# A change to a kernel

A Trainium2 kernel in raw Bass. Each change is traced through the code before it is run; then its result is given, and at the end why.

## The inputs

From the reference program:

~~~python
kernel_name = 'mk_conv_seq_d2_conv_nchw512_r2_78c13a'
~~~

The reference program's inputs, by name, type and shape:

~~~text
x: float32 [2, 256, 32, 32]
L0_conv_bn1_g: float32 [256]
L0_conv_bn1_b: float32 [256]
L0_conv_bn2_g: float32 [256]
L0_conv_bn2_b: float32 [256]
L0_conv_qw: float32 [8, 32, 32]
L0_conv_kw: float32 [8, 32, 32]
L0_conv_vw: float32 [8, 32, 32]
L0_conv_out_w: float32 [256, 256]
L0_conv_out_b: float32 [256]
L0_conv_off_dw_w: float32 [32, 1, 6, 6]
L0_conv_off_dw_b: float32 [32]
L0_conv_off_pw_w: float32 [2, 32]
L0_conv_cpb_w1: float32 [2, 64]
L0_conv_cpb_b1: float32 [64]
L0_conv_cpb_w2: float32 [64, 64]
L0_conv_cpb_b2: float32 [64]
L0_conv_cpb_w3: float32 [64, 1]
L0_conv_cpb_b3: float32 [1]
L0_conv_mlp_w1: float32 [1024, 256]
L0_conv_mlp_b1: float32 [1024]
L0_conv_mlp_w2: float32 [256, 1024]
L0_conv_mlp_b2: float32 [256]
L1_conv_W_qkv: float32 [256, 768]
L1_conv_b_qkv: float32 [768]
L1_conv_W_out: float32 [256, 256]
L1_conv_b_out: float32 [256]
~~~

## The kernel

This version passes the check below. Parts that the changes do not touch are left out, as marked.

~~~python
import concourse.bass as bass
from concourse import mybir
from contextlib import ExitStack
import numpy as np
P = 128
B, C, H, W = 2, 256, 32, 32
N = H * W
CT = C // P
T = B * CT
NH, D = 8, 32
G = B * NH
HP = P // D
KD = 8
J = KD * KD
FT = 4 * C // P
TAPS, STRIDE = 6, 4
PADW, PADR = W + 2, 36
CH = 64
HALF = N // 2
NK = N // P
# ... lines 21 to 32 stand in the diff
WS_POOL = 4
UNITS = 2 * NK
# ... lines 35 to 41 stand in the diff
NVEC = _at
def build(nc, d, out):
    fp32, bf16, fp16, fp32r = mybir.dt.float32, mybir.dt.bfloat16, mybir.dt.float16, mybir.dt.float32r
    i32 = mybir.dt.int32
    ALU, ACT, AX = mybir.AluOpType, mybir.ActivationFunctionType, mybir.AxisListType
    ctx = ExitStack()
    with ctx:
        def sb(name, shape, dt=fp32):
            return ctx.enter_context(nc.sbuf_tensor(name, shape, dt))
        def sem(name):
            return ctx.enter_context(nc.semaphore(name))
# ... lines 53 to 59 stand in the diff
        ident = sb("ident", [P, P])
        gridj = sb("gridj", [2 * G, J])
        gridq = sb("gridq", [2 * G, W])
        X = sb("X", [P, T, N])
        XN = sb("XN", [P, T, N])
        qpad = sb("qpad", [P, T * PADR + 4, PADW])
        qw = sb("qw", [P, CT, P])
        kw = sb("kw", [P, CT, P])
        vw = sb("vw", [P, CT, P])
        outw = sb("outw", [P, CT, C])
        m1 = sb("m1", [P, CT, 4 * C])
        m2 = sb("m2", [P, FT, C])
        late = qpad[:, :, :].rearrange("p a b -> p (a b)")
# ... lines 73 to 76 left out
        conv = sb("conv", [P, T * 9, KD])
        gel = sb("gel", [P, T * 9, KD])
        pwl = sb("pwl", [P, T, 2, G])
        off = sb("off", [2 * G, J])
# ... lines 81 to 105 stand in the diff
        smax, ssum, srec = ([sb(f"{n}{i}", [P, NK]) for i in range(2)] for n in ("smax", "ssum", "srec"))
        pos = BT[0:2 * G, 0:4, :].rearrange("p a b -> p (a b)")
        pp = BT[0:2 * G, 4:8, :].rearrange("p a b -> p (a b)")
        pn = BT[0:2 * G, 8:12, :].rearrange("p a b -> p (a b)")
        s3 = BT[0:2 * G, 12:16, :].rearrange("p a b -> p (a b)")
# ... lines 111 to 113 left out
        prob = [big[:, 10 + i // 2, HALF * (i % 2):HALF * (i % 2 + 1)] for i in range(4)]
        ao = big[:, 2:6, :]
        hm = big[:, 6:10, :].rearrange("p a b -> p (a b)").rearrange("p (f n) -> p f n", f=FT)
        spt = [qpad[:, :, :].rearrange("p a b -> p (a b)")[0:2 * G, N * a:N * (a + 1)].bitcast(bf16) for a in range(3)]
# ... lines 118 to 125 stand in the diff
            return vec[:, a:a + n]
        ld_vec, ld_bd, ld_w1, ld_late, ld_w2 = (sem(x) for x in ("ld_vec", "ld_bd", "ld_w1", "ld_late", "ld_w2"))
        ld_x = [sem(f"ld_x{b}") for b in range(B)]
        cleared = sem("cleared")
        dve_chain = sem("dve_chain")
        scales_ready, xn_ready, q_ready, q_saved = (sem(x) for x in ("scales_ready", "xn_ready", "q_ready", "q_saved"))
        xT_ready, xT_saved, conv_ready, gelu_ready = (sem(x) for x in ("xT_ready", "xT_saved", "conv_ready", "gelu_ready"))
        pwl_ready, pw_ready, off_ready, gxy_ready = (sem(x) for x in ("pwl_ready", "pw_ready", "off_ready", "gxy_ready"))
        grid_out, grid_in, w1p_ready, wl1_ready, wl1_saved = (sem(x) for x in ("grid_out", "grid_in", "w1p_ready", "wl1_ready", "wl1_saved"))
        pn_ready, ln_ready, sparts_ready, s_in = (sem(x) for x in ("pn_ready", "ln_ready", "sparts_ready", "s_in"))
        s_out = [sem(f"s_out{a}") for a in range(3)]
        ws_ready, kv_ready, kv_saved, k_ready, v_ready, k_saved, v_saved = (
# ... lines 138 to 145 stand in the diff
            sem(x) for x in ("shifted", "exped", "normed", "aT_ready", "aT_saved", "o_ready", "o_saved"))
        y_ready, x1_ready, xn2_ready, hid_ready, hid_saved, m_ready, x2_ready = (
            sem(x) for x in ("y_ready", "x1_ready", "xn2_ready", "hid_ready", "hid_saved", "m_ready", "x2_ready"))
        p_ready, f_hi, f_lo = (sem(x) for x in ("p_ready", "f_hi", "f_lo"))
        parts_out = [sem("parts_out0"), sem("parts_out1")]
        rec_done, qw_scaled, kv_cleared = sem("rec_done"), sem("qw_scaled"), sem("kv_cleared")
        vv_ready, vv_saved = sem("vv_ready"), sem("vv_saved")
        st_in = [sem("st_in0"), sem("st_in1")]
        sc_ready, mx_ready, pr_ready, pT_ready, pTh_ready, pTl_ready, oo_ready, oo_saved = (
            sem(x) for x in ("sc_ready", "mx_ready", "pr_ready", "pT_ready", "pTh_ready", "pTl_ready", "oo_ready", "oo_saved"))
        pF_ready, pFh_ready, pFl_ready = sem("pF_ready"), sem("pFh_ready"), sem("pFl_ready")
        v_done = sem("v_done")
        sums_column, o_sum, o_done = sem("sums_column"), sem("o_sum"), sem("o_done")
        rT_ready, rT_saved, fin_ready, fin_saved, stored = (
            sem(x) for x in ("rT_ready", "rT_saved", "fin_ready", "fin_saved", "stored"))
        V = big[:, 0:4, :].rearrange("p a b -> p (a b)").rearrange("p (n j d) -> p n j d", j=NK, n=G)
        V3 = BT[:, 0:13, :].rearrange("p a b -> p (a b)").bitcast(bf16)[:, 0:NK * G * VW].rearrange("p (n j w) -> p n j w", j=NK, n=G)
# ... lines 163 to 169 left out
        part = [[XN[:, 2 * i + a, :].bitcast(fp32r) for a in range(2)] for i in range(2)]
# ... lines 171 to 180 left out
        def _(sp):
            sp.dma_start(vec[:, :], d["vecs"]).then_inc(ld_vec, 16)
            for b in range(B):
                sp.dma_start(X[:, CT * b:CT * (b + 1), :], x_v[:, b]).then_inc(ld_x[b], 16)
            sp.dma_start(ident[:, :], d["ident"]).then_inc(ld_vec, 16)
            sp.dma_start(gridj[:, :], d["gridj"]).then_inc(ld_vec, 16)
            sp.dma_start(gridq[:, :], d["gridq"]).then_inc(ld_vec, 16)
            for h in range(2):
                sp.dma_start(w2[CH * h:CH * (h + 1), :], d["cw2"]).then_inc(ld_w2, 16)
            sp.dma_start(perm[:, :], d["perm"]).then_inc(ld_w2, 16)
            sp.wait_ge(cleared, 3)
            for w, src in ((qw, "qwT"), (kw, "kwT"), (vw, "vwT")):
                for h in range(HP):
                    sp.dma_start(w[D * h:D * (h + 1), :, D * h:D * (h + 1)],
                                 d[src].rearrange("(t h) c o -> h c t o", h=HP)[h]).then_inc(ld_bd, 16)
            sp.wait_ge(gxy_ready, 1)
            sp.dma_start(grid_d, gxy[:, :]).then_inc(grid_out, 16)
# ... lines 198 to 227 stand in the diff
            sp.wait_ge(wl1_saved, 1)
# ... lines 229 to 234 stand in the diff
                for a, ready in enumerate((f_hi, f_lo)):
                    sp.wait_ge(ready, n + 1)
                    sp.dma_start(dst[a, P * t:P * (t + 1), :], part[which][a].bitcast(fp32)).then_inc(parts_out[which], 16)
            def load_head(i, n):
# ... lines 239 to 258 left out
            for n in range(T):
                for hf in range(2):
                    sp.wait_ge(fin_saved, 2 * n + hf + 1)
                    sp.dma_start(out_v[:, n // CT, n % CT, HALF * hf:HALF * (hf + 1)],
                                 X[:, n, HALF * hf:HALF * (hf + 1)]).then_inc(stored, 16)
# ... lines 264 to 281 stand in the diff
                row = PADR * t + 1
                pool.tensor_copy(XN[:, t, :].rearrange("p (a b) -> p a b", b=W), qpad[:, row:row + H, 1:1 + W]).then_inc(q_copied, 1)
# ... lines 284 to 296 stand in the diff
                pool.tensor_tensor(pr, pr, srec[u % 2][:, :].unsqueeze(2).to_broadcast((P, NK, J)), ALU.mult).then_inc(normed, 1)
            pool.wait_ge(ld_late, 16 * 6)
            pool.tensor_scalar(wqkv[:, :, 0:C], wqkv[:, :, 0:C], SCALE, None, ALU.mult).then_inc(qw_scaled, 1)
            pool.tensor_scalar(v("bq", 0, CT), v("bq", 0, CT), SCALE, None, ALU.mult).then_inc(qw_scaled, 1)
            pool.wait_ge(aT_ready, G)
            pool.memset(V3[:, :, :, 3 * D:VW], 1.0 / PSCALE).then_inc(sums_column, 1)
            def low0T(u):
                pool.tensor_tensor(PTL[u % 2][:, 0:HALF], PF[u % 2], PTH[u % 2][:, 0:HALF], ALU.subtract).then_inc(pFl_ready, 1)
            def add_up(u, k):
                pool.wait_ge(oo_saved, UNITS * k + u + 3)
                pool.tensor_tensor(OS[u % 2], O3[u % 2][:, 0:D], O3[u % 2][:, D:2 * D], ALU.add).then_inc(o_sum, 1)
                pool.wait_ge(o_sum, UNITS * k + u + 1)
                pool.tensor_tensor(RES[:, u % NK, 2 * k + u // NK, :], OS[u % 2], O3[u % 2][:, 2 * D:3 * D], ALU.add).then_inc(o_done, 1)
# ... lines 310 to 314 left out
            with pool.Fori(0, G // 2) as k:
                for i in range(UNITS):
                    pool.wait_ge(pFh_ready, UNITS * k + i + 2)
                    low0T(i + 1)
                    if i >= 1:
                        add_up(i - 1, k)
# ... lines 321 to 327 stand in the diff
                act.wait_ge(ld_x[t // CT], 16)
                act.activation(XN[:, t, :], X[:, t, :], ACT.Identity, scale=sc[:, t % CT:t % CT + 1],
                               bias=v("bn1_b", t % CT)).then_inc(xn_ready, 1)
            for r in range(2 * T):
                act.wait_ge(xT_ready, r + 1)
                act.activation(xnT[:, r // 2, HALF * (r % 2):HALF * (r % 2 + 1)], bank(r), ACT.Identity).then_inc(xT_saved, 1)
            act.wait_ge(conv_ready, 1)
            act.activation(gel[:, :, :], conv[:, :, :], ACT.Gelu, bias=v("dw_b")).then_inc(gelu_ready, 1)
            act.wait_ge(pw_ready, 1)
            act.activation(off[:, :], ps[0:2 * G, 0:J], ACT.Tanh).then_inc(off_ready, 1)
            act.wait_ge(pn_ready, 1)
            act.activation(pp, pp, ACT.Ln, bias=1.0).then_inc(ln_ready, 1)
            act.wait_ge(pn_ready, 2)
            act.activation(pn, pn, ACT.Ln, bias=1.0).then_inc(ln_ready, 1)
            act.wait_ge(grid_in, 16)
            for i in range(NK + 1):
                dst, src, pixel = (hx[:, :], gb[:, 0, :], v("px")) if i == 0 else (wsm[:, i - 1, :], gb[:, 1, :], v("py", i - 1))
# ... lines 345 to 350 stand in the diff
            act.wait_ge(kv_cleared, 2)
            for h in range(HP):
                act.activation(ks[D * h:D * (h + 1), :, h, :], bank(2)[D * h:D * (h + 1), 0:T * J].rearrange("p (t j) -> p t j", t=T),
                               ACT.Identity, scale=SCALE).then_inc(k_saved, 1)
            act.wait_ge(v_ready, 1)
            for i in range(2):
                act.activation(vs[J * i:J * (i + 1), :, :, D * i:D * (i + 1)],
# ... lines 358 to 374 stand in the diff
                    act.activation(prob[u % 4], prob[u % 4], ACT.Exp).then_inc(exped, 1)
                if u >= 2:
                    e = u - 2
                    t, i = e // 4, e % 4
# ... lines 379 to 381 left out
                    act.activation(att[t % 2][:, :, :, P * i:P * (i + 1)], bank(2 + e % 2).rearrange("p (h c q) -> p h c q", h=2, c=2),
                                   ACT.Identity).then_inc(aT_saved, 1)
                    if i == 1 and t >= 1:
                        act.wait_ge(o_ready, t)
                        act.activation(ao[:, t - 1, :], bank(4 + 2 * ((t - 1) % 2), 2), ACT.Identity).then_inc(o_saved, 1)
            act.wait_ge(o_ready, T)
            act.activation(ao[:, T - 1, :], bank(4 + 2 * ((T - 1) % 2), 2), ACT.Identity).then_inc(o_saved, 1)
            for n in range(T):
                for ct in range(CT):
                    b, hf = n // 2, n % 2
                    act.wait_ge(x1_ready, CT * n + ct + 1)
                    act.activation(XN[:, CT * b + ct, HALF * hf:HALF * (hf + 1)], X[:, CT * b + ct, HALF * hf:HALF * (hf + 1)],
                                   ACT.Identity, scale=sc[:, CT + ct:CT + ct + 1], bias=v("bn2_b", ct)).then_inc(xn2_ready, 1)
            for n in range(T):
                for f in range(FT):
                    act.wait_ge(hid_ready, FT * n + f + 1)
                    act.activation(hm[:, f, :], bank(f % 4), ACT.Gelu, bias=v("mlp_b1", f)).then_inc(hid_saved, 1)
            act.wait_ge(qw_scaled, 2)
            for n in range(2 * T):
# ... lines 401 to 406 left out
                act.activation(part[i][0], bank(2 * i, 2), ACT.Identity, bias=v(("bq", "bk")[which], t % CT)).then_inc(f_hi, 1)
            def exps(u):
                act.activation(PR[u % 2], bank(2 * (u % 2), 2), ACT.Exp, bias=aneg[u % 2][:, :]).then_inc(pr_ready, 1)
            def full0(u):
                act.activation(PF[u % 2], bank(4), ACT.Copy, scale=PSCALE).then_inc(pF_ready, 1)
            def high1T(u):
                act.activation(PTH[u % 2][:, HALF:N], bank(5), ACT.Copy, scale=PSCALE).then_inc(pTh_ready, 1)
            def outputs(u, k):
# ... lines 415 to 417 left out
                act.activation(O3[u % 2], bank(6 + u % 2)[:, 0:3 * D], ACT.Copy, scale=arec[u % 2][:, :]).then_inc(oo_saved, 1)
# ... lines 419 to 438 left out
            for n in range(2 * T):
                act.wait_ge(rT_ready, n + 1)
                act.activation(rT[:, n // 2, HALF * (n % 2):HALF * (n % 2 + 1)], bank(n % 4), ACT.Identity).then_inc(rT_saved, 1)
        @block.vector
        def _(dve):
            chain = [0]
            def link(ins):
                chain[0] += 1
                ins.then_inc(dve_chain, 1)
                dve.wait_ge(dve_chain, chain[0])
# ... lines 449 to 455 stand in the diff
            link(dve.tensor_tensor(w1p[:, 2, :], w1r[:, :], w1p[:, 1, :], ALU.subtract))
            dve.tensor_copy(w1f[:, :, :], w1p[:, :, :]).then_inc(w1p_ready, 1)
            dve.wait_ge(cleared, 5)
            for h in range(HP):
                for t in range(T):
                    last = dve.tensor_copy(pwl[D * h:D * (h + 1), t, :, HP * t + h], vec[D * h:D * (h + 1), VEC["pw"][0]:VEC["pw"][0] + 2])
            last.then_inc(pwl_ready, 1)
            for r in range(2 * T):
                t, hf = r // 2, r % 2
                dve.wait_ge(q_ready, r + 1)
                row = PADR * t + 1 + (H // 2) * hf
                dve.tensor_copy(qpad[:, row:row + H // 2, 1:1 + W], bank(r).rearrange("p (a b) -> p a b", b=W)).then_inc(q_saved, 1)
            dve.wait_ge(q_saved, 2 * T)
            for tap in range(TAPS * TAPS):
                ky, kx = tap // TAPS, tap % TAPS
                src = qpad[:, ky:ky + STRIDE * (T * 9 - 1) + 1:STRIDE, kx:kx + STRIDE * (KD - 1) + 1:STRIDE]
                if tap == 0:
                    link(dve.tensor_scalar(conv[:, :, :], src, v("dw_w", 0), None, ALU.mult))
                else:
                    link(dve.scalar_tensor_tensor(conv[:, :, :], src, v("dw_w", tap), conv[:, :, :], ALU.mult, ALU.add))
            dve.sem_inc(conv_ready, 1)
            dve.wait_ge(off_ready, 1)
            link(dve.scalar_tensor_tensor(vpos[:, :], off[:, :], 4.0, gridj[:, :], ALU.mult, ALU.add))
            link(dve.tensor_scalar(npos[:, :], vpos[:, :], 2.0 / (KD - 1), -1.0, ALU.mult, ALU.add))
            link(dve.tensor_scalar(gxy[:, :], npos[:, :], 1.0, W / 2.0, ALU.add, ALU.mult))
            link(dve.tensor_scalar(gxy[:, :], gxy[:, :], -0.5, None, ALU.add))
            dve.sem_inc(gxy_ready, 1)
            shape = (2 * G, J, W)
            r3 = "p (j q) -> p j q"
            link(dve.tensor_tensor(pos.rearrange(r3, j=J), gridq[:, :].unsqueeze(1).to_broadcast(shape),
                                   npos[:, :].unsqueeze(2).to_broadcast(shape), ALU.subtract))
            dve.tensor_scalar(pp, pos, 0.0, None, ALU.max).then_inc(pn_ready, 1)
            dve.tensor_scalar(pn, pos, -1.0, 0.0, ALU.mult, ALU.max).then_inc(pn_ready, 1)
            link(dve.memset(w3s[:, :], 0.0))
            for h in range(2):
# ... lines 491 to 497 stand in the diff
            link(dve.tensor_tensor(pos, s3, spt[0], ALU.subtract))
            dve.tensor_copy(spt[1], pos).then_inc(sparts_ready, 1)
            dve.wait_ge(sparts_ready, 2)
            dve.tensor_tensor(spt[2], pos, spt[1], ALU.subtract).then_inc(sparts_ready, 1)
            dve.wait_ge(wl1_ready, 1)
            dve.tensor_copy(wl1[:, :, :], bank(0)[:, 0:4 * CH].rearrange("p (k c) -> p k c", k=4)).then_inc(wl1_saved, 1)
            dve.wait_ge(hat_ready, 1)
# ... lines 505 to 525 stand in the diff
                if u < G:
                    sim = bank(u % 2).rearrange("p (i j) -> p i j", j=J)
                    dve.wait_ge(qk_ready, u + 1)
                    dve.tensor_reduce(smax[u % 2][:, :], sim, AX.X, ALU.max).then_inc(max_found, 1)
                if u >= 1:
                    pr = prob[(u - 1) % 4].rearrange("p (i j) -> p i j", j=J)
                    dve.wait_ge(exped, u)
                    dve.tensor_reduce(ssum[(u - 1) % 2][:, :], pr, AX.X, ALU.add).then_inc(sum_found, 1)
                if u < G:
                    dve.wait_ge(max_found, u + 1)
                    dve.tensor_scalar(smax[u % 2][:, :], smax[u % 2][:, :], v("cb3"), None, ALU.add).then_inc(max_moved, 1)
# ... lines 537 to 541 left out
                if u < G:
# ... lines 543 to 545 left out
                    dve.scalar_tensor_tensor(prob[u % 4].rearrange("p (i j) -> p i j", j=J), sim, v("cb3"),
                                             smax[u % 2][:, :].unsqueeze(2).to_broadcast(shape), ALU.add, ALU.subtract).then_inc(shifted, 1)
            for n in range(T):
                b, hf = n // 2, n % 2
                for ct in range(CT):
# ... lines 551 to 553 left out
                    dve.scalar_tensor_tensor(xs, bank(r % 4), v("out_b", ct), xs, ALU.add, ALU.add).then_inc(x1_ready, 1)
            for n in range(T):
                b, hf = n // 2, n % 2
                for ct in range(CT):
# ... lines 558 to 561 left out
                    dve.scalar_tensor_tensor(xs, bank(4 + r % 4), v("mlp_b2", ct), xs, ALU.add, ALU.add).then_inc(x2_ready, 1)
            for n in range(2 * NK):
                b, jt = n // NK, n % NK
                dve.wait_ge(vv_ready, n + 1)
                dve.tensor_tensor(V[:, NH * b:NH * (b + 1), jt, :], bank(4 + n % 4)[:, 0:C].rearrange("p (n d) -> p n d", d=D),
                                  bv[:, :, :], ALU.add).then_inc(vv_saved, 1)
            def v_part(n, b):
# ... lines 569 to 575 left out
                elif n == 1:
                    ins = dve.scalar_tensor_tensor(vr, v0, 1.0 / PSCALE, v3[0], ALU.mult, ALU.subtract)
                elif n == 2:
                    ins = dve.tensor_copy(v3[1], vr)
                else:
                    ins = dve.tensor_tensor(v3[2], vr, v3[1], ALU.subtract)
# ... lines 582 to 584 left out
            for n in range(2 * T):
# ... lines 586 to 588 left out
                dve.scalar_tensor_tensor(part[i][1], bank(2 * i, 2), v(("bq", "bk")[which], t % CT), part[i][0].bitcast(fp32),
                                         ALU.add, ALU.subtract).then_inc(f_lo, 1)
# ... lines 591 to 593 left out
            def high0T(u):
                dve.tensor_copy(PTH[u % 2][:, 0:HALF], PF[u % 2]).then_inc(pFh_ready, 1)
            def low1T(u):
                dve.scalar_tensor_tensor(PTL[u % 2][:, HALF:N], bank(5), PSCALE, PTH[u % 2][:, HALF:N],
                                         ALU.mult, ALU.subtract).then_inc(pTl_ready, 1)
# ... lines 599 to 623 left out
            for n in range(2 * T):
                b, ct, hf = n // 4, n // 2 % 2, n % 2
                xs = X[:, CT * b + ct, HALF * hf:HALF * (hf + 1)]
                dve.wait_ge(fin_ready, n + 1)
# ... lines 628 to 636 stand in the diff
            pe.wait_ge(ld_vec, 64)
            for r in range(2 * T):
                pe.wait_ge(q_saved, r + 1)
                for i in range(4):
                    k = 4 * (r % 2) + i
                    last = pe.transpose(bank(r)[:, P * i:P * (i + 1)], XN[:, r // 2, P * k:P * (k + 1)], ident[:, :])
# ... lines 643 to 645 left out
            pe.wait_ge(xT_saved, 2 * T)
            for t in range(T):
                last = pe.matmul(ps[0:2 * G, 0:J], pwl[:, t, :, :].rearrange("p c g -> p (c g)"), gel[:, 9 * t:9 * t + KD, :],
# ... lines 649 to 654 stand in the diff
                    for a in range(3):
                        last = pe.matmul(bank(0)[CH * h:CH * (h + 1), CH * k:CH * (k + 1)], sel[:, a, k, :], w1f[:, a, :],
                                         start=(a == 0), stop=(a == 2))
            last.then_inc(wl1_ready, 1)
            for k in range(NK):
# ... lines 660 to 663 left out
                for t in range(T):
                    for h in range(HP):
                        g = HP * t + h
                        last = pe.matmul(ps[D * h:D * (h + 1), 512 + J * t:512 + J * (t + 1)],
                                         xnT[:, t, P * k + D * h:P * k + D * (h + 1)], wsm[:, k, J * g:J * (g + 1)],
                                         start=(k == 0 and t == 0), stop=(k == NK - 1), skip_group_check=True)
            last.then_inc(kv_ready, 1)
            pe.wait_ge(kv_saved, 1)
            for t in range(T):
                last = pe.matmul(bank(2)[:, J * t:J * (t + 1)], kw[:, t % CT, :], kvs[:, t, :], start=True, stop=True)
            last.then_inc(k_ready, 1)
            for t in range(T):
                for i in range(2):
# ... lines 677 to 733 stand in the diff
                    pe.wait_ge(shifted, u - 1)
                sim = bank(u % 2).rearrange("p (f h j) -> p f h j", f=2, h=HP)
                for h in range(HP):
                    pe.matmul(sim[:, :, h, :], BT[:, HP * t + h, P * i:P * (i + 1)], perm[:, :],
                              start=(h == 0), stop=False, skip_group_check=True)
                for hf in range(2):
                    last = pe.matmul(bank(u % 2)[:, 256 * hf:256 * (hf + 1)], XN[:, t, P * (4 * hf + i):P * (4 * hf + i + 1)],
                                     ks[:, t, :, :].rearrange("p h j -> p (h j)"), start=False, stop=True, skip_group_check=True)
                last.then_inc(qk_ready, 1)
            def values(t):
# ... lines 744 to 746 left out
                for hf in range(2):
                    for c in range(2):
                        a = 512 * (4 + 2 * (t % 2) + hf)
# ... lines 750 to 757 stand in the diff
            pe.wait_ge(v_saved, 2)
            sims(0)
            sims(1)
            for u in range(G):
# ... lines 762 to 768 left out
                for i in range(4):
                    last = pe.transpose(bank(2 + u % 2)[:, P * i:P * (i + 1)], prob[u % 4][:, P * i:P * (i + 1)], ident[:, :])
# ... lines 771 to 774 left out
            for n in range(T):
                b, hf = n // 2, n % 2
# ... lines 777 to 785 left out
            for n in range(T):
                b, hf = n // 2, n % 2
# ... lines 788 to 873 left out
            for n in range(2 * T):
                t, hf = n // 2, n % 2
# ... lines 876 to 883 left out
            for n in range(2 * T):
                b, ct, hf = n // 4, n // 2 % 2, n % 2
# ... lines 886 to 892 left out
def kernel(**inputs):
    import numpy as _np
# ... lines 895 to 897 left out
    a = {k: _np.asarray(v) for k, v in inputs.items()}
    L0, L1 = "L0_conv_", "L1_conv_"
    def col(x):
        return x.reshape(-1, P).T
    def rep(x, n):
        return _np.tile(x, (n, 1))
    bqkv = a[L1 + "b_qkv"].reshape(NH, 3, D)
    part = _np.arange(P)
    vecs = _np.concatenate([
# ... lines 907 to 931 stand in the diff
        "x": a["x"].reshape(B, C, N), "vecs": vecs, "ident": _np.eye(P, dtype=_np.float32),
# ... lines 933 to 939 stand in the diff
    }
    arrays = {k: _np.ascontiguousarray(v) for k, v in arrays.items()}
    nc = _bacc.Bacc("TRN2", target_bir_lowering=False, num_devices=1)
    d = {k: nc.dram_tensor("in_" + k, v.shape, _mybir.dt.from_np(v.dtype), kind="ExternalInput").ap() for k, v in arrays.items()}
    out = nc.dram_tensor("out", (B, C, N), _mybir.dt.float32, kind="ExternalOutput").ap()
    build(nc, d, out)
    r = _run(nc, [{"in_" + k: v for k, v in arrays.items()}], core_ids=[0])
    return _np.asarray(r.results[0]["out"]).reshape(B, C, H, W)
~~~

## The check

Each version is built for the chip and then run in the instruction-level simulator with its race detector on. The run must end, and the outputs must be finite and agree with the reference within bounds. A version can fail by a data race, a semaphore race, a deadlock, NaN or inf, wrong values, a read of memory that it has not written, or a refusal by the build. The simulator fills memory that was never written with NaN and refuses most reads of bytes that still belong to an earlier tile.

## Change 1, to the kernel above

~~~diff
--- before.py
+++ after.py
@@ -21,12 +21,13 @@
 BN_INV = 1.0 / float(np.sqrt(np.float32(1.0 + 1e-5)))
 SCALE = D ** -0.5
 CHUNKS, PAIRS = 8, 32
-AHEADQ, AHEAD1 = 2, 4
-HRING, H2RING, BURST = 4, 8, 4
+PIECE = 16
+AHEADQ, AHEAD1 = 2, 6
+HRING, H2RING, BURST, ZRING = 4, 8, 4, 3
 PARTS_S = [0, 0, 1, 1, 0, 2]
 PARTS_W = [0, 1, 0, 1, 2, 0]
 NR = len(PARTS_S)
-KROWS = 32 + 16 + 2 * NR
+KROWS = 32 + 16 + NR + 3
 Q_STACK, K_STACK = [0, 0, 1, 1], [0, 1, 0, 1]
 VW = 3 * D + 1
 PSCALE = 2.0 ** 12
@@ -35,7 +36,7 @@
 VEC = {}
 _at = 0
 for _n, _w in [("bn1_g", 2), ("bn1_b", 2), ("bn2_g", 2), ("bn2_b", 2), ("out_b", 2), ("mlp_b2", 2), ("b_out", 2),
-               ("mlp_b1", 8), ("dw_w", 36), ("dw_b", 1), ("cb1", 1), ("cb2", 1), ("cw1T", 2), ("cw3", 1), ("one_rows", 1), ("cb3", 1), ("pw", 2),
+               ("mlp_b1", 8), ("dw_w", 36), ("dw_b", 1), ("cw1x", 1), ("cw1y", 1), ("cb1", 1), ("zero", 1), ("cb2", 1), ("cw3", 1), ("one_rows", 1), ("cb3", 1), ("pw", 2),
                ("bq", 2), ("bk", 2), ("px", 1), ("py", 8)]:
     VEC[_n] = (_at, _w)
     _at += _w
@@ -53,7 +54,8 @@
         def dram(name, shape, dt):
             return nc.dram_tensor(name, shape, dt, kind="Internal").ap()
         grid_d = dram("grid_d", [2 * G, J], fp32)
-        s_d = dram("s_d", [3, 2, G, J * W], bf16)
+        s_f = dram("s_f", [2 * G, J * W], fp32)
+        s_d = dram("s_d", [3, G, J * W], bf16)
         q_d = dram("q_d", [2, G * D, N], fp32)
         k_d = dram("k_d", [2, G * D, N], fp32)
         vec = sb("vec", [P, NVEC])
@@ -81,25 +83,26 @@
         vpos = sb("vpos", [2 * G, J])
         npos = sb("npos", [2 * G, J])
         gxy = sb("gxy", [2 * G, J])
-        w1s = sb("w1s", [3, CH])
-        w1r = sb("w1r", [3, CH])
-        w1p = sb("w1p", [3, 3, CH], bf16)
+        w1s = sb("w1s", [2, CH])
+        w1r = sb("w1r", [2, CH])
+        w1p = sb("w1p", [2, 3, CH], bf16)
         wl1 = sb("wl1", [P, 4, CH], bf16)
         w2 = sb("w2", [P, CH])
         w3s = sb("w3s", [P, 64])
         perm = sb("perm", [P, P])
-        w1f = sb("w1f", [3, 3, CH])
-        sx = sb("sx", [P, G + 1, CHUNKS, W], bf16)
-        sy = sb("sy", [P, G + 1, CHUNKS, W], bf16)
+        w1f = sb("w1f", [2, 3, CH])
+        neg = sb("neg", [P, 2])
+        S = sb("S", [P, G, CHUNKS, W], bf16)
+        raw = sb("raw", [P, 2, J // 2 * W])
+        U = sb("U", [P, HALF])
         BT = sb("BT", [P, G, HALF])
         big = sb("big", [P, 12, N])
         kvs = sb("kvs", [P, T, J])
         ks = sb("ks", [P, T, HP, J])
         vs = sb("vs", [P, T, 2, 2 * D])
-        mv = [sb(f"mv{i}", [P, N], bf16) for i in range(2)]
         gb = m1[:, :, :]
         hx = m2[:, 0:4, :].rearrange("p a b -> p (a b)")
-        sel = m2[0:3, 4:7, :].rearrange("p a b -> p (a b)").rearrange("p (a k n) -> p a k n", a=3, k=4)
+        sel = m2[0:2, 4:7, :].rearrange("p a b -> p (a b)").rearrange("p (a k n) -> p a k n", a=3, k=4)
         h1h, h1l = sb("h1h", [P, 4, HALF], fp32r), sb("h1l", [P, 4, HALF], fp32r)
         h1 = [big[:, 4 + i, :] for i in range(HRING)]
         h2 = [big[:, i + i // 4 * 4, :] for i in range(H2RING)]
@@ -118,8 +121,8 @@
         ps = ctx.enter_context(nc.psum_tensor("ps", [P, 8 * 512], fp32))
         def bank(i, n=1):
             return ps[:, 512 * i:512 * (i + n)]
-        z1 = [bank(i) for i in range(3)]
-        z2 = [bank(3, 2), bank(5, 2)]
+        z2 = [bank(2 * i, 2) for i in range(ZRING)]
+        V1 = bank(6)
         zb = bank(7)
         def v(name, i=0, n=1):
             a = VEC[name][0] + i
@@ -138,8 +141,10 @@
             sem(x) for x in ("ws_ready", "kv_ready", "kv_saved", "k_ready", "v_ready", "k_saved", "v_saved"))
         abs_ready, hat_ready, ws_pool = sem("abs_ready"), sem("hat_ready"), sem("ws_pool")
         q_copied, qk_ready = sem("q_copied"), sem("qk_ready")
-        mv_ready, z1_ready, h1_ready, z2_ready, h2_ready, l3_done = (
-            sem(x) for x in ("mv_ready", "z1_ready", "h1_ready", "z2_ready", "h2_ready", "l3_done"))
+        raw_in, uv_ready, h1_ready, z2_ready, h2_ready, l3_done = (
+            sem(x) for x in ("raw_in", "uv_ready", "h1_ready", "z2_ready", "h2_ready", "l3_done"))
+        sf_ready, sf_out, fold_ready, fold_saved, neg_ready = (
+            sem(x) for x in ("sf_ready", "sf_out", "fold_ready", "fold_saved", "neg_ready"))
         bias_saved, w3_ready = sem("bias_saved"), sem("w3_ready")
         max_found, max_moved, sum_found, sum_inverted = (sem(x) for x in ("max_found", "max_moved", "sum_found", "sum_inverted"))
         shifted, exped, normed, aT_ready, aT_saved, o_ready, o_saved = (
@@ -198,30 +203,31 @@
             sp.wait_ge(grid_out, 16)
             sp.dma_start(gb[:, :, :].rearrange("p a b -> p (a b)"),
                          grid_d.rearrange("a b -> (a b)").partition_broadcast(P)).then_inc(grid_in, 16)
-            sv = s_d.rearrange("a c g (m n) -> a c m g n", m=8)
+            sv = s_d.rearrange("a g (m n) -> a m g n", m=8)
+            sf = s_f.rearrange("(c g) n -> g c n", c=2)
+            def load_raw(g):
+                for x in range(2):
+                    sp.dma_start(raw[CH * x:CH * (x + 1), :, :], sf[g][:, N * x:N * (x + 1)].partition_broadcast(CH)).then_inc(raw_in, 16)
             def send(a):
                 sp.wait_ge(sparts_ready, a + 1)
-                sp.dma_start(s_d[a].rearrange("c g n -> (c g) n"), spt[a]).then_inc(s_out[a], 16)
-            def place(c, r):
-                dst = (sx, sy)[c]
-                row = NR * c + r
-                sp.dma_start(dst[row:row + 113:16, 0:G, :, :].rearrange("p g a b -> p g (a b)"), sv[PARTS_S[r], c]).then_inc(s_in, 16)
+                sp.dma_start(s_d[a], spt[a][G:2 * G, :]).then_inc(s_out[a], 16)
+            def place(r):
+                sp.dma_start(S[r:r + 113:16, :, :, :].rearrange("p g a b -> p g (a b)"), sv[PARTS_S[r]]).then_inc(s_in, 16)
+            sp.wait_ge(sf_ready, 1)
+            sp.dma_start(s_f, s3).then_inc(sf_out, 16)
             send(0)
+            sp.wait_ge(sf_out, 16)
+            load_raw(0)
             sp.wait_ge(s_out[0], 16)
-            sp.wait_ge(cleared, 6 + G + 1)
-            rows = [[(c, r) for r in range(NR) if PARTS_S[r] == a for c in range(2)] for a in range(3)]
-            for c, r in rows[0][:3]:
-                place(c, r)
-            send(1)
-            for c, r in rows[0][3:]:
-                place(c, r)
-            sp.wait_ge(s_out[1], 16)
-            send(2)
-            for c, r in rows[1]:
-                place(c, r)
-            sp.wait_ge(s_out[2], 16)
-            for c, r in rows[2]:
-                place(c, r)
+            sp.wait_ge(cleared, 7)
+            rows = [[r for r in range(NR) if PARTS_S[r] == a] for a in range(3)]
+            for a in range(3):
+                if a > 0:
+                    sp.wait_ge(s_out[a], 16)
+                for r in rows[a]:
+                    place(r)
+                if a < 2:
+                    send(a + 1)
             sp.wait_ge(ws_pool, WS_POOL)
             sp.wait_ge(ws_ready, NK - WS_POOL)
             sp.wait_ge(q_copied, T)
@@ -229,6 +235,9 @@
             for dst, src, n in ((outw, "out_wT", CT), (m1, "m1T", CT), (m2, "m2T", FT), (wqkv, "wqkv", CT), (wout, "wout", CT)):
                 sp.dma_start(dst[:, :, :], d[src].rearrange("(t p) n -> p t n", p=P)).then_inc(ld_late, 16)
             sp.dma_start(bv[:, :, :], d["bv"].partition_broadcast(P)).then_inc(ld_late, 16)
+            for g in range(1, G):
+                sp.wait_ge(uv_ready, 4 * g)
+                load_raw(g)
             def send_parts(n):
                 which, t = n % 2, n // 2
                 dst = (q_d, k_d)[which]
@@ -264,18 +273,14 @@
             sp.wait_ge(stored, 16 * 2 * T)
         @block.gpsimd
         def _(pool):
-            for m in (qw[:, :, :], kw[:, :, :], vw[:, :, :], qpad[:, :, :], pwl[:, :, :, :], sy[:, :, :, :]):
+            for m in (qw[:, :, :], kw[:, :, :], vw[:, :, :], qpad[:, :, :], pwl[:, :, :, :]):
                 pool.memset(m, 0.0).then_inc(cleared, 1)
             for m in (ks[:, :, :, :], vs[:, :, :, :]):
                 pool.memset(m, 0.0).then_inc(kv_cleared, 1)
             pool.wait_ge(ld_vec, 64)
-            for g in range(G + 1):
-                pool.tensor_copy(sx[:, g, :, :], v("one_rows").unsqueeze(2).to_broadcast((P, CHUNKS, W))).then_inc(cleared, 1)
-            def spread(i, g, jj):
-                shape = (P, H, W)
-                pool.tensor_tensor(mv[i][:, :].rearrange("p (a b) -> p a b", a=H),
-                                   sx[:, g, jj, :].unsqueeze(1).to_broadcast(shape),
-                                   sy[:, g, jj, :].unsqueeze(2).to_broadcast(shape), ALU.add).then_inc(mv_ready, 1)
+            for i in range(2):
+                pool.tensor_copy(S[:, 8 * i:8 * (i + 1), :, :].rearrange("p g a b -> p (g a) b"),
+                                 v("one_rows").unsqueeze(2).to_broadcast((P, 8 * CHUNKS, W))).then_inc(cleared, 1)
             pool.wait_ge(q_saved, 2 * T)
             pool.wait_ge(xT_ready, 2 * T)
             for t in range(T):
@@ -284,13 +289,6 @@
             for k in range(WS_POOL):
                 pool.wait_ge(hat_ready, k + 2)
                 pool.tensor_tensor(wsm[:, k, :], wsm[:, k, :], hx[:, :], ALU.mult).then_inc(ws_pool, 1)
-            pool.wait_ge(s_in, 16 * 2 * NR)
-            spread(0, 0, 0)
-            spread(1, 0, 1)
-            for g in range(G):
-                for c in range(2, CHUNKS + 2):
-                    pool.wait_ge(z1_ready, PAIRS * g + 4 * (c - 1))
-                    spread(c % 2, g + c // CHUNKS, c % CHUNKS)
             for u in range(G):
                 pr = prob[u % 4].rearrange("p (i j) -> p i j", j=J)
                 pool.wait_ge(sum_inverted, u + 1)
@@ -321,7 +319,6 @@
                 add_up(UNITS - 1, k)
         @block.scalar
         def _(act):
-            act.dma_start(w1s[:, :], d["cw1"]).then_inc(ld_w1, 16)
             act.dma_start(sel, d["sel"]).then_inc(ld_w1, 16)
             act.wait_ge(scales_ready, 1)
             for t in range(T):
@@ -345,6 +342,17 @@
                 act.activation(dst, src, ACT.Abs, scale=-1.0, bias=pixel).then_inc(abs_ready, 1)
                 act.wait_ge(abs_ready, i + 1)
                 act.activation(dst, dst, ACT.Relu, scale=-1.0, bias=1.0).then_inc(hat_ready, 1)
+            def operands(p):
+                g, hc = p // 2, p % 2
+                piece = raw[:, :, :].rearrange("p d (k c q) -> p d k (c q)", k=4, c=CHUNKS)[:, :, :, HALF // 4 * hc:HALF // 4 * (hc + 1)]
+                act.wait_ge(raw_in, 32 * (g + 1))
+                if p > 0:
+                    act.wait_ge(h1_ready, PIECE * p)
+                act.activation(U[:, :].rearrange("p (k n) -> p k n", k=4), piece[:, 0], ACT.Identity, scale=v("cw1x")).then_inc(uv_ready, 1)
+                act.activation(V1.rearrange("p (k n) -> p k n", k=4), piece[:, 1], ACT.Identity, scale=neg[:, 0:1],
+                               bias=neg[:, 1:2]).then_inc(uv_ready, 1)
+            act.wait_ge(neg_ready, 1)
+            operands(0)
             act.wait_ge(kv_ready, 1)
             act.activation(kvs[:, :, :], bank(1)[:, 0:T * J].rearrange("p (t j) -> p t j", t=T), ACT.Identity).then_inc(kv_saved, 1)
             act.wait_ge(k_ready, 1)
@@ -358,17 +366,14 @@
                                bank(3)[J * i:J * (i + 1), :].rearrange("p (t c o) -> p t c o", t=T, c=2)[:, :, :, D * i:D * (i + 1)],
                                ACT.Identity).then_inc(v_saved, 1)
             def relu2(m):
-                act.activation(h2[m % H2RING], z2[m % 2], ACT.Relu, bias=v("cb2")).then_inc(h2_ready, 1)
-            for m in range(AHEADQ):
+                act.activation(h2[m % H2RING], z2[m % ZRING], ACT.Relu).then_inc(h2_ready, 1)
+            for m in range(PAIRS * G):
                 act.wait_ge(z2_ready, m + 1)
+                if m >= H2RING:
+                    act.wait_ge(l3_done, m // BURST - 1)
                 relu2(m)
-            for g in range(G):
-                for i in range(PAIRS):
-                    m = PAIRS * g + i + AHEADQ
-                    act.wait_ge(z2_ready, m + 1)
-                    if m >= H2RING:
-                        act.wait_ge(l3_done, m // BURST - 1)
-                    relu2(m)
+                if m % PIECE == PIECE - HRING and m // PIECE + 1 < 2 * G:
+                    operands(m // PIECE + 1)
             for u in range(G + 2):
                 if u < G:
                     act.wait_ge(shifted, u + 1)
@@ -449,7 +454,10 @@
             dve.wait_ge(ld_vec, 64)
             dve.tensor_scalar(sc[:, 0:CT], v("bn1_g", 0, CT), BN_INV, None, ALU.mult).then_inc(scales_ready, 1)
             dve.tensor_scalar(sc[:, CT:2 * CT], v("bn2_g", 0, CT), BN_INV, None, ALU.mult)
-            dve.wait_ge(ld_w1, 32)
+            dve.tensor_scalar(neg[:, :], v("cw1y", 0, 2), -1.0, None, ALU.mult).then_inc(neg_ready, 1)
+            dve.wait_ge(fold_ready, 1)
+            dve.tensor_copy(w1s[:, :], bank(7)[0:2, 0:CH]).then_inc(fold_saved, 1)
+            dve.wait_ge(fold_saved, 1)
             link(dve.tensor_copy(w1p[:, 0, :], w1s[:, :]))
             link(dve.tensor_tensor(w1r[:, :], w1s[:, :], w1p[:, 0, :], ALU.subtract))
             link(dve.tensor_copy(w1p[:, 1, :], w1r[:, :]))
@@ -491,7 +499,8 @@
                 last = dve.tensor_copy(w3s[CH * h:CH * (h + 1), 31 + h:32 + h], vec[CH * h:CH * (h + 1), VEC["cw3"][0]:VEC["cw3"][0] + 1])
             last.then_inc(w3_ready, 1)
             dve.wait_ge(ln_ready, 2)
-            link(dve.tensor_tensor(s3, pp, pn, ALU.subtract))
+            dve.tensor_tensor(s3, pp, pn, ALU.subtract).then_inc(sf_ready, 1)
+            dve.wait_ge(sf_ready, 1)
             dve.wait_ge(q_copied, T)
             dve.tensor_copy(spt[0], s3).then_inc(sparts_ready, 1)
             dve.wait_ge(sparts_ready, 1)
@@ -505,21 +514,26 @@
             for k in range(WS_POOL, NK):
                 dve.wait_ge(hat_ready, k + 2)
                 dve.tensor_tensor(wsm[:, k, :], wsm[:, k, :], hx[:, :], ALU.mult).then_inc(ws_ready, 1)
-            def relu1(m):
-                for a in range(2):
-                    n = 2 * (m % PAIRS) + a
-                    dve.tensor_scalar(h1[m % HRING][:, HALF * a:HALF * (a + 1)], z1[n % 3], 0.0, None, ALU.max).then_inc(h1_ready, 1)
+            def hidden1(m):
+                c, w, hf = m % PAIRS // 4, m % 4 // 2, m % 2
+                shape = (P, 2, HALF // W, W)
+                r5 = "p (w y c q) -> p w y c q"
+                u, vv = (x.rearrange(r5, w=2, y=2, c=4)[:, w, :, c % 4, :] for x in (U[:, :], V1))
+                dve.tensor_tensor(h1[m % HRING].rearrange("p (y a b) -> p y a b", y=2, b=W), u.unsqueeze(2).to_broadcast(shape),
+                                  vv[:, :, HALF // W * hf:HALF // W * (hf + 1)].unsqueeze(3).to_broadcast(shape), ALU.max).then_inc(h1_ready, 1)
             dve.sem_inc(bias_saved, 1)
-            for m in range(AHEAD1):
-                dve.wait_ge(z1_ready, m + 1)
-                relu1(m)
-            for g in range(G):
-                for m in range(AHEAD1, PAIRS + AHEAD1):
-                    dve.wait_ge(z1_ready, PAIRS * g + m + 1)
-                    dve.wait_ge(z2_ready, PAIRS * g + m - HRING + 1)
-                    relu1(m)
-                dve.wait_ge(l3_done, PAIRS // BURST * (g + 1))
-                dve.tensor_copy(BT[:, g, :], zb).then_inc(bias_saved, 1)
+            dve.wait_ge(kv_ready, 1)
+            for m in range(PAIRS * G + AHEAD1):
+                if m < PAIRS * G:
+                    if m % PIECE == 0:
+                        dve.wait_ge(uv_ready, 2 * (m // PIECE + 1))
+                    if m >= HRING:
+                        dve.wait_ge(z2_ready, m - HRING + 1)
+                    hidden1(m)
+                g = (m - AHEAD1 + 1) // PAIRS - 1
+                if g >= 0 and (m - AHEAD1 + 1) % PAIRS == 0:
+                    dve.wait_ge(l3_done, PAIRS // BURST * (g + 1))
+                    dve.tensor_copy(BT[:, g, :], zb).then_inc(bias_saved, 1)
             dve.wait_ge(bias_saved, G + 1)
             shape = (P, NK, J)
             for u in range(G + 1):
@@ -628,9 +642,15 @@
                 dve.scalar_tensor_tensor(xs, bank(4 + n % 4), v("b_out", ct), xs, ALU.add, ALU.add).then_inc(fin_saved, 1)
         @block.tensor
         def _(pe):
+            pe.wait_ge(ld_vec, 64)
+            pe.wait_ge(ld_w2, 16 * 3)
+            pe.matmul(bank(7)[0:2, 0:CH], v("cw1y", 0, 2)[0:CH, :], w2[0:CH, :], start=True, stop=False)
+            pe.matmul(bank(7)[0:2, 0:CH], v("zero", 0, 2)[0:CH, :], ident[0:CH, 0:CH], start=False, stop=True).then_inc(fold_ready, 1)
             pe.wait_ge(ld_bd, 16 * 3 * HP)
             for t in range(T):
                 pe.wait_ge(xn_ready, t + 1)
+                if t == T - 1:
+                    pe.wait_ge(fold_saved, 1)
                 for hf in range(2):
                     pe.matmul(bank(2 * t + hf), qw[:, t % CT, :], XN[:, t, HALF * hf:HALF * (hf + 1)],
                               start=True, stop=True).then_inc(q_ready, 1)
@@ -649,6 +669,7 @@
                                  start=(t == 0), stop=(t == T - 1))
             last.then_inc(pw_ready, 1)
             pe.wait_ge(w1p_ready, 1)
+            pe.wait_ge(ld_w1, 16)
             pe.wait_ge(off_ready, 1)
             for k in range(4):
                 for h in range(2):
@@ -677,57 +698,49 @@
                     last = pe.matmul(bank(3)[J * i:J * (i + 1), P * t:P * (t + 1)], kvs[:, t, :], vw[:, t % CT, :],
                                      start=True, stop=True)
             last.then_inc(v_ready, 1)
-            def layer1(m, g):
-                i = m % PAIRS
-                c, w, hf = m // 4, m % 4 // 2, m % 2
-                if m % 4 == 0:
-                    pe.wait_ge(mv_ready, CHUNKS * g + c + 1)
-                for r in range(2):
-                    for a in range(2):
-                        last = pe.matmul(z1[(2 * i + r) % 3][CH * a:CH * (a + 1), :], wl1[CH * r:CH * r + KROWS, 2 * w + a, :],
-                                         mv[c % 2][CH * r:CH * r + KROWS, HALF * hf:HALF * (hf + 1)], start=True, stop=True)
-                last.then_inc(z1_ready, 1)
+            def offset(m):
+                g, c, w, hf = m // PAIRS, m % PAIRS // 4, m % 4 // 2, m % 2
+                rows = HALF // W
+                for y in range(2):
+                    for x in range(2):
+                        pe.matmul(z2[m % ZRING][CH * y:CH * (y + 1), HALF * x:HALF * (x + 1)],
+                                  wl1[CH * x:CH * x + KROWS, 2 * w + y, :],
+                                  S[CH * x:CH * x + KROWS, g, c, rows * hf:rows * (hf + 1)].unsqueeze(2).to_broadcast((KROWS, rows, W)),
+                                  start=True, stop=False, skip_group_check=True)
             def layer2(m):
-                for r in range(2):
-                    for a in range(2):
-                        last = pe.matmul(z2[m % 2][CH * a:CH * (a + 1), HALF * r:HALF * (r + 1)], w2[CH * r:CH * (r + 1), :],
-                                         h1[m % HRING][CH * r:CH * (r + 1), HALF * a:HALF * (a + 1)], start=True, stop=True)
+                for y in range(2):
+                    for x in range(2):
+                        last = pe.matmul(z2[m % ZRING][CH * y:CH * (y + 1), HALF * x:HALF * (x + 1)], w2[CH * x:CH * (x + 1), :],
+                                         h1[m % HRING][CH * x:CH * (x + 1), HALF * y:HALF * (y + 1)],
+                                         start=False, stop=True, skip_group_check=True)
                 last.then_inc(z2_ready, 1)
             def layer3(m):
-                a = 31 - 2 * (m // 2)
+                a = 31 - 2 * (m % PAIRS // 2)
                 for k in range(4):
                     last = pe.matmul(zb[32 * k:32 * (k + 1), :], w3s[:, a:a + 32],
                                      h2[(m + k // 2) % H2RING][:, HALF * (k % 2):HALF * (k % 2 + 1)],
-                                     start=(m == 0), stop=(m == PAIRS - 2))
+                                     start=(m % PAIRS == 0), stop=(m % PAIRS == PAIRS - 2))
                 return last
-            pe.wait_ge(ld_w2, 16 * 3)
             pe.wait_ge(w3_ready, 1)
             pe.wait_ge(wl1_saved, 1)
+            pe.wait_ge(s_in, 16 * NR)
             pe.wait_ge(k_saved, HP)
             pe.wait_ge(v_saved, 2)
-            def by_dve(m):
-                return 2 * (m + 1)
-            for m in range(2):
-                if m == 1:
-                    pe.wait_ge(h1_ready, 1)
-                layer1(m, 0)
-            for m in range(AHEADQ):
-                pe.wait_ge(h1_ready, by_dve(m) + 1)
-                layer1(m + 2, 0)
-                layer2(m)
-            for g in range(G):
-                for i in range(PAIRS):
-                    m = PAIRS * g + i + AHEADQ
-                    pe.wait_ge(h1_ready, by_dve(m + 1) if i + AHEAD1 == PAIRS else by_dve(m) + 1)
-                    layer1(i + AHEAD1, g)
-                    pe.wait_ge(h2_ready, m - 1)
+            for m in range(PAIRS * G + AHEADQ):
+                if m < PAIRS * G:
+                    if m >= ZRING:
+                        pe.wait_ge(h2_ready, m - ZRING + 1)
+                    offset(m)
+                    pe.wait_ge(h1_ready, m + 1)
                     layer2(m)
-                    if i % BURST == BURST - 1:
-                        if i == BURST - 1:
-                            pe.wait_ge(bias_saved, g + 1)
-                        for n in range(i - BURST + 1, i, 2):
-                            last = layer3(n)
-                        last.then_inc(l3_done, 1)
+                n = m - AHEADQ + 1
+                if n > 0 and n % BURST == 0:
+                    if n % PAIRS == BURST:
+                        pe.wait_ge(bias_saved, n // PAIRS + 1)
+                    pe.wait_ge(h2_ready, n)
+                    for i in range(n - BURST, n, 2):
+                        last = layer3(i)
+                    last.then_inc(l3_done, 1)
             def sims(u):
                 t, i = u // 4, u % 4
                 if u >= 2:
@@ -750,8 +763,7 @@
                         last = pe.matmul(ps[2 * D * c:2 * D * (c + 1), a:a + HALF], vs[:, t, c, :], att[t % 2][:, hf, c, :],
                                          start=True, stop=True)
                 last.then_inc(o_ready, 1)
-            pe.wait_ge(h1_ready, 2 * (PAIRS * G + AHEAD1))
-            pe.wait_ge(h2_ready, PAIRS * G + AHEADQ)
+            pe.wait_ge(h2_ready, PAIRS * G)
             pe.wait_ge(bias_saved, G + 1)
             pe.wait_ge(q_copied, T)
             pe.wait_ge(k_saved, HP)
@@ -907,25 +919,23 @@
         col(a[L0 + "bn1_g"]), col(a[L0 + "bn1_b"]), col(a[L0 + "bn2_g"]), col(a[L0 + "bn2_b"]), col(a[L0 + "out_b"]),
         col(a[L0 + "mlp_b2"]), col(a[L1 + "b_out"]), col(a[L0 + "mlp_b1"]),
         rep(a[L0 + "off_dw_w"].reshape(D, TAPS * TAPS), HP), rep(a[L0 + "off_dw_b"].reshape(D, 1), HP),
-        rep(a[L0 + "cpb_b1"].reshape(CH, 1), 2), rep(a[L0 + "cpb_b2"].reshape(CH, 1), 2),
-        rep(a[L0 + "cpb_w1"].T, 2), rep(a[L0 + "cpb_w3"], 2), (part % 32 // 3 == 4).astype(_np.float32).reshape(P, 1),
+        rep(a[L0 + "cpb_w1"].T, 2), rep(a[L0 + "cpb_b1"].reshape(CH, 1), 2), _np.zeros((P, 1), _np.float32),
+        rep(a[L0 + "cpb_b2"].reshape(CH, 1), 2), rep(a[L0 + "cpb_w3"], 2), (part % 16 // 3 == 2).astype(_np.float32).reshape(P, 1),
         rep(a[L0 + "cpb_b3"].reshape(1, 1), P),
         rep(a[L0 + "off_pw_w"].T, HP), col(bqkv[:, 0].reshape(-1)), col(bqkv[:, 1].reshape(-1)),
         (part % W).reshape(P, 1).astype(_np.float32),
         (4 * _np.arange(NK)[None, :] + (part // W)[:, None]).astype(_np.float32)], axis=1)
-    sel = _np.zeros((3, 3, 4, CH), _np.float32)
-    for q in range(2):
-        for jh in range(2):
-            k = 2 * q + jh
+    sel = _np.zeros((2, 3, 4, CH), _np.float32)
+    for w in range(2):
+        for y in range(2):
             for r in range(NR):
-                for c in range(2):
-                    sel[c, PARTS_W[r], k, 32 * q + 16 * jh + NR * c + r] = 1.0
+                sel[0, PARTS_W[r], 2 * w + y, 32 * w + 16 * y + r] = 1.0
             for r in range(3):
-                sel[2, r, k, 32 * q + 2 * NR + r] = 1.0
+                sel[1, r, 2 * w + y, 32 * w + 16 * y + NR + r] = 1.0
     perm = _np.zeros((P, P), _np.float32)
     for row in range(P):
-        k, c, w, half = row // 32, row % 32 // 4, row % 4 // 2, row % 2
-        perm[row, J * (k // 2) + 16 * (2 * half + w) + 8 * (k % 2) + c] = 1.0
+        k, c, w, y = row // 32, row % 32 // 4, row % 4 // 2, row % 2
+        perm[row, J * (k // 2) + 8 * (4 * (k % 2) + 2 * w + y) + c] = 1.0
     j = _np.arange(J)
     gq = (2.0 * _np.arange(W, dtype=_np.float32) / _np.float32(W - 1) - 1.0).astype(_np.float32)
     arrays = {
@@ -933,7 +943,7 @@
         "gridj": _np.concatenate([_np.tile(j % KD, (G, 1)), _np.tile(j // KD, (G, 1))]).astype(_np.float32),
         "gridq": _np.tile(gq, (2 * G, 1)),
         "qwT": a[L0 + "qw"].transpose(0, 2, 1), "kwT": a[L0 + "kw"].transpose(0, 2, 1), "vwT": a[L0 + "vw"].transpose(0, 2, 1),
-        "cw1": _np.concatenate([a[L0 + "cpb_w1"], a[L0 + "cpb_b1"].reshape(1, CH)]), "cw2": a[L0 + "cpb_w2"],
+        "cw2": a[L0 + "cpb_w2"],
         "sel": sel, "perm": perm,
         "out_wT": a[L0 + "out_w"].T, "m1T": a[L0 + "mlp_w1"].T, "m2T": a[L0 + "mlp_w2"].T,
         "wqkv": a[L1 + "W_qkv"].reshape(C, NH, 3, D).transpose(0, 2, 1, 3).reshape(C, 3 * C), "wout": a[L1 + "W_out"], "bv": bqkv[:, 2],
~~~

### Trace

1. Inventory, in diff order.
- Constants: AHEAD1=6, ZRING=3, PIECE=16, KROWS=32+16+6+3=57.
- VEC: `cw1x, cw1y, cb1, zero, cb2` become adjacent.
- DRAM: `s_f` is added and `s_d` loses its coordinate axis.
- SBUF: `w1s/w1r/w1p/w1f` shrink to 2 rows; `neg`, `S`, `raw`, `U` replace `sx`, `sy`, `mv`.
- PSUM: `z2` is banks 0-5 in pairs, `V1` bank 6, `zb` bank 7.
- Semaphores: `raw_in, uv_ready, sf_*, fold_*, neg_ready`.
- SP: `s_f` store, raw loads, new places. Pool: fills `S`, spread removed. ACT: `operands`, `relu2` without bias. DVE: `fold` copy, `hidden1`. PE: fold matmul, `offset`, accumulating `layer2`. Host: `vecs`, `sel`, `perm`.

2. Algebra. U = w1x·sx, and V = neg0·sy + neg1 = -(w1y·sy+b1). relu(U-V) = max(U,V) - V, so layer 2 needs W2ᵀmax(U,V) plus W2ᵀ(w1y·sy+b1) plus b2. The fold's `v("cw1y", 0, 2)` holds cw1y and cb1, giving rows w1y·W2 and b1·W2. Its second matmul uses columns zero and cb2 against the identity, adding b2 to row 1 only. Dropping the bias in `relu2` is therefore consistent.

3. Fold order. PE waits `ld_vec` 64 (vec, ident, gridj, gridq) and `ld_w2` 48 (two halves and perm); SP issues all of these before its `cleared` wait. Could the q projection overwrite bank 7 early? At t=3 it would, but `pe.wait_ge(fold_saved, 1)` stands there. DVE raises `scales_ready` before waiting on `fold_ready`, so ACT is not held. `w1s` is written before its first read, behind `fold_saved`.

4. `sel` and `wl1`. `m2[0:2, 4:7]` gives 768 elements = 3·4·64. Only one ACT DMA now raises `ld_w1`, and PE waits 16 for it. Row 32w+16y+r takes part PARTS_W[r] of row 0; r=6..8 take the three parts of row 1. The last row is 48+8=56, inside 57. `one_rows` is 1 where part%16 is 6, 7 or 8, matching.

5. `S`. Pool raises `cleared` to 5 with memsets and to 7 with the two copies; SP waits 7. Places: r=0,1,4, then 2,3, then 5, each after its `s_out`. Partition 16m+r gets block m of 256 elements, so j=8m+c with m=4x+2w+y. Six DMAs make `s_in` 96, which PE awaits. All three `s_out` are waited on before the late loads can touch `qpad`.

6. `raw`. `s_f` is stored after `sf_ready` and read after `sf_out` 16. `raw[64x..]` takes j=32x..32x+31 of both coordinates: [64,2,1024], equal to the source slice. Each g adds 32 to `raw_in`; g=1 is loaded only at `uv_ready` 4, after two pieces of two increments, so no foreign increment can fill a count. `s3` lies in BT 12:16; DVE overwrites BT[12] only far after `uv_ready`, which follows `raw_in` and hence `sf_out`.

7. `operands` views. Piece k=2w+y takes c=4hc..4hc+3; `hidden1` reads w, all y, c%4. Pieces 0 and 1 serve c 0-3 and 4-7. Output (y,16,32) fills 1024 columns: x varies along b, y along a. The DVE instruction takes one PSUM input, V1, and one SBUF input, within the one-PSUM-input limit that the Trainium skill gives. Three free dimensions fit the three 3-D patterns of that instruction form.

8. Is V1 or U overwritten while read? `operands(p)` waits `h1_ready` 16p; DVE at m=16p waits `uv_ready` 2(p+1). They alternate. Bank 6 held the earlier q and transposed x; ACT itself consumed the latter in order with its waits. PE writes only banks 0-5 and 7 in the loop, so no engine shares bank 6 with them at once.

9. First trips. PE m=0: `offset(0)`, wait `h1_ready` 1, layer2. At m=3, `h2_ready` 1 frees z2[0]. At m=5, n=4: `bias_saved` 1 comes from the `sem_inc`; layer3 covers 0 and 2 after `h2_ready` 4. ACT m=8 waits `l3_done` 1, freeing h2[0]. ACT m=12 runs relu2, then `operands(1)` waits `h1_ready` 16; hidden1(15) needs `z2_ready` 12, already implied by 13. No cycle appears.

10. Middle trip. ACT m=28 loads piece 2 after `h1_ready` 32. PE m=33 gives n=32, and `l3_done` reaches 8. DVE m=37 runs hidden1(37), needing `z2_ready` 34, then copies BT[0]. PE m=37 has n=36, 36%32=4, and waits `bias_saved` 2; its earlier need, `h1_ready` 38, is met before the copy. The chain advances.

11. Last trips. PE ends at m=513 with n=512, `l3_done` 128. DVE ends at m=517: 512%32=0, g=15, `bias_saved` 17. ACT stops `operands` at p=31. SP's last raw load waits `uv_ready` 60.

12. Accumulation. `offset` starts bank x on partitions 64y..64y+63 with start=True, which by the Trainium skill's PSUM page clears only that bank and the written quadrants. The four (x,y) regions are disjoint, so each `layer2` with start=False adds to its own. Row tile x writes bank x only, so two row tiles never meet in a bank. The moving operand is [57,16,32], 512 columns.

13. Layer 3 and `perm`. Row 32k+4c+2w+y holds x=k%2, hf=k//2. `perm` maps it to J·hf+8(4x+2w+y)+c, the j of step 5.

14. Removed waits. Pool loses the `z1_ready` loop, but its next step waits `sum_inverted`. DVE gains `kv_ready` before writing h1 in `big`. PE's tail wait on `h1_ready` is subsumed by `bias_saved` 17 and `h2_ready` 512. Where `xnT` and `wsm` live is left out; `kv_ready` covers PE's reads of both.

15. Space: `sx`, `sy`, `mv` free 17408+4096 bytes per partition; `S`, `raw`, `U` take 18432. Usage falls.

16. Weighing. No fault was found. The riskiest new access is V1 in bank 6, written by ACT and read by DVE over 16 trips; `act.wait_ge(h1_ready, PIECE * p)` with the matching `uv_ready` wait closes it. The forecast is a pass; some doubt remains over left-out aliases in `big`.

Verdict before the run: it passes the check (chance of passing: 82 in 100).

### Result

The version passed the check. It also gave the right result on a Trainium2 chip.

## Why change 1 passed

A near version failed with a data race:

~~~text
RaceCondition: Single-core race (core 0)
WRITE(big) without proper synchronization with prior op READ(big) which is PE instruction #71, but this WRITE is only synchronized with PE instructions through #70.
Prior Instruction I-4722 :  PE Matmult wait:S[ws_pool]>=1 out=[dt.float32@ps_set+512:[[4096, 32], [1, 64]]] in=[dt.float32@big_set+4096:[[12288, 128], [1, 64]], dt.float32@big_set:[[12288, 128], [1, 32]]] start_tensor_calc=True stop_tensor_calc=False tile_size=(128, 32) tile_position=(0, 0) 
[cut]
~~~

From that version to this one:

~~~diff
--- before.py
+++ after.py
@@ -523,4 +523,5 @@
                                   vv[:, :, HALF // W * hf:HALF // W * (hf + 1)].unsqueeze(3).to_broadcast(shape), ALU.max).then_inc(h1_ready, 1)
             dve.sem_inc(bias_saved, 1)
+            dve.wait_ge(kv_ready, 1)
             for m in range(PAIRS * G + AHEAD1):
                 if m < PAIRS * G:
~~~

The weak place is the first write into `h1`. `h1` is `big[:, 4 + i, :]`, so `h1[0]` starts at element 4096 of a `big` row. The message shows a PE matmul reading `big_set+4096`, 64 columns, into `ps_set+512`, which is bank 1. That fits the kv accumulation `wsm[:, k, J * g:J * (g + 1)]`, which ends in `last.then_inc(kv_ready, 1)`.

In the kernel before the change, `relu1` waited on `z1_ready`, raised by layer 1 matmuls that PE issues after the kv matmuls. The Trainium skill says matmuls complete in program order, so that wait also covered the kv reads.

`hidden1` waits on `uv_ready` instead. ACT raises it in `operands(0)`, before its own `act.wait_ge(kv_ready, 1)`, so it says nothing about PE's kv reads. `dve.wait_ge(kv_ready, 1)` supplies the order.

Without that single line the checker reported a write to `big` synchronized with PE only through #70, against a read by #71. The printed part of the message does not name the writer. The added wait stands on the vector queue just before the `hidden1` loop, and from `m = 4` on `hidden1` waits on `z2_ready`, which PE raises after the kv matmuls; so the writer is `hidden1(0)`, the one earlier call that writes `h1[0]`.

The deciding rule comes from the code and the message: engines run independently, so a write over bytes that another engine reads needs a wait that follows that read. No chip run of the near version is shown.

The trace in hindsight. The forecast was right. Step 14 decided it: "DVE gains `kv_ready` before writing h1 in `big`" is exactly the line whose absence raced. That step rested on left-out lines for where `wsm` and `xnT` live; the message places the operand read by PE at `big_set+4096`, the start of `h1[0]`, and the other at `big_set`. Step 16 named `V1` in bank 6 as the riskiest access, while the near run broke on `h1`; its doubt over aliases in `big` is settled for this pair. The 16 trips of step 16 can only count the values of `g`: `operands` writes `V1` 32 times, for `p` from 0 to 31.

To carry over. When a stage's input moves to another engine, so that a wait on a PE result disappears, check which earlier PE reads that wait also covered, and that a new wait orders them before the first write into the reused buffer.
